# A change to a kernel

A Trainium2 kernel in raw Bass. Each change is traced through the code before it is run; then its result is given, and at the end why.

## The inputs

From the reference program:

~~~python
kernel_name = 'mk_gnn_preln_d1_gnn_r64_e48b2e'
_drawn_inputs = setup_inputs
def setup_inputs(seed: int=0):
    np.random.seed(seed)
    _w = jnp.asarray
    def _rec_inputs():
        import jax
        import jax.numpy as jnp
        _gk = jax.random.key(seed)
        x = -0.0005121 + 1.001 * jax.random.normal(jax.random.fold_in(_gk, 1), (100000, 64), jnp.float32)
        src = jax.random.randint(jax.random.fold_in(_gk, 2), (25000,), 0, 100000, jnp.int32)
        dst = jax.random.randint(jax.random.fold_in(_gk, 3), (25000,), 0, 100000, jnp.int32)
        _o = jnp.argsort(dst, stable=True)
        src = src[_o]
        dst = dst[_o]
        edge_attr_64 = -6.74381e-05 + 0.999835 * jax.random.normal(jax.random.fold_in(_gk, 11), (25000, 64), jnp.float32)
        return (x, src, dst, edge_attr_64)
    x, src, dst, edge_attr_64 = _rec_inputs()
    def _L0_gnn_setup():
        import jax, jax.numpy as jnp
        import numpy as np
        N_NODES = 50000
        N_EDGES = 1250000
        D_NODE = 64
        D_EDGE = 64
        M_OUT = 64
        U_OUT = 64
        key = jax.random.key(seed)
        k1, k2, k3, k4, k5, k6 = jax.random.split(key, 6)
        H = jax.random.normal(k1, (N_NODES, D_NODE), dtype=jnp.float32)
        Xe = jax.random.normal(k2, (N_EDGES, D_EDGE), dtype=jnp.float32)
        id_Xe = jax.random.randint(k3, (2, N_EDGES), 0, N_NODES, dtype=jnp.int64)
        M_W = jax.random.normal(k4, (M_OUT, D_NODE + D_EDGE), dtype=jnp.float32) * 0.05
        M_b = jnp.zeros((M_OUT,), dtype=jnp.float32)
        U_W = jax.random.normal(k5, (U_OUT, D_NODE + M_OUT), dtype=jnp.float32) * 0.05
        U_b = jnp.zeros((U_OUT,), dtype=jnp.float32)
        return {'H': H, 'Xe': Xe, 'id_Xe': id_Xe, 'M_W': M_W, 'M_b': M_b, 'U_W': U_W, 'U_b': U_b}
    _L0_gnn_all = _L0_gnn_setup()
    _L0_gnn_in = {k: v for k, v in _L0_gnn_all.items() if k in ('M_W', 'M_b', 'U_W', 'U_b')}
    del _L0_gnn_all
    return {'x': x, 'src': src, 'dst': dst, 'edge_attr_64': edge_attr_64, 'L0_gnn_M_W': _L0_gnn_in['M_W'], 'L0_gnn_M_b': _L0_gnn_in['M_b'], 'L0_gnn_U_W': _L0_gnn_in['U_W'], 'L0_gnn_U_b': _L0_gnn_in['U_b']}
def setup_inputs(seed=0):
    import zlib
    import numpy as np
    out = dict(_drawn_inputs(seed))
    spreads = {'L0_gnn_M_b': (0.0, 0.741), 'L0_gnn_U_b': (0.0, 0.1)}
    factors = {}
    for name, (base, spread) in spreads.items():
        noise = np.random.default_rng([zlib.crc32(name.encode()), seed]).standard_normal(out[name].shape)
        drawn = base * np.exp(spread * noise) if base else spread * noise
        out[name] = jnp.asarray(drawn.astype(out[name].dtype))
    for name, factor in factors.items():
        out[name] = (out[name] * factor).astype(out[name].dtype)
    return out
~~~

## The kernel

This version passes the check below. Parts that the changes do not touch are left out, as marked.

~~~python
import concourse.bass as bass
from concourse import mybir
from concourse.alu_op_type import AluOpType as ALU
from contextlib import ExitStack
F32 = mybir.dt.float32
I32 = mybir.dt.int32
ACT = mybir.ActivationFunctionType
AX = mybir.AxisListType
P = 128
D = 64
EPS = 1e-5
def gnn_kernel(nc, x, src, dst, edge_attr, M_W, M_b, U_W, U_b, out):
    N = x.shape[0]
    E = src.shape[0]
    G = 8
    GROUP = 2 * P
    CHUNK = G * GROUP
    CHUNKS = N // CHUNK
    HEAD = N - CHUNKS * CHUNK
    HEAD_G = HEAD // GROUP
    HEAD_P = (HEAD - HEAD_G * GROUP) // 2
    R = 2 * G
    HALF = R // 2 * D
    NX = 4
    PAIRS = CHUNKS // 2
    assert CHUNKS % NX == 0 and HEAD % 2 == 0
    J = 8
    BLOCK = P * J
    BLOCKS = -(-E // BLOCK)
    REST_P = (E - (BLOCKS - 1) * BLOCK) // J
    LAG = 3
    assert REST_P * J == E - (BLOCKS - 1) * BLOCK and BLOCKS % 2 == 1 and LAG % 2 == 1
    assert PAIRS - 1 + 2 == BLOCKS and (BLOCKS - LAG - 2) % 2 == 0
    HALF_AT, NODE_AT, YW = 2 * D, 2 * D + 1, 2 * D + 4
    WINDOW = 112
    TILES = -(-E // P)
    FAR = 1 << 20
    FINE = 200
    COARSE = E // FINE
    Q = (CHUNKS + 1) * G // 4
    assert COARSE * FINE == E and COARSE <= P and Q <= P
    ctx = ExitStack()
    with ctx:
        def sb(name, shape, dt=F32):
            return ctx.enter_context(nc.sbuf_tensor(name, shape, dt))
        given = []
        def sem(name, n=0):
            s = ctx.enter_context(nc.semaphore(name))
            if n:
                given.append((s, n))
            return s
        def over(s, n):
            return n + sum(g for t, g in given if t is s)
        messages = nc.dram_tensor("messages", [BLOCKS * BLOCK, YW], F32, kind="Internal").ap()
        table = nc.dram_tensor("table", [(CHUNKS + 1) * CHUNK, D], F32, kind="Internal").ap()
        first_dram = nc.dram_tensor("first_dram", [4 * Q], I32, kind="Internal").ap()
# ... lines 57 to 65 left out
        MH, ME, UH, UZ = range(4)
# ... lines 67 to 88 left out
        unfit_sum = sb("unfit_sum", [P, 1])
        general = sb("general", [1, 1], I32)
        xs = [sb(f"xs{k}", [P, R, D]) for k in range(NX)]
        win = [sb(f"win{k}", [P, G, YW]) for k in range(NX)]
        xc = [sb(f"xc{k}", [P, R, D]) for k in range(2)]
        sq = sb("sq", [P, R, D])
        total = sb("total", [P, R])
        var = sb("var", [P, R])
        dev = sb("dev", [P, R])
        rdev = sb("rdev", [P, R])
        base = sb("base", [P, 1])
        hit = [sb(f"hit{k}", [P, G, P]) for k in range(2)]
        hT = [sb(f"hT{k}", [P, 2, HALF]) for k in range(2)]
        res = [sb(f"res{k}", [P, R, D]) for k in range(2)]
        src_all = sb("src_all", [P, BLOCKS, J], I32)
        dst_all = sb("dst_all", [P, BLOCKS, J], I32)
        half_i = sb("half_i", [P, BLOCKS, J], I32)
        odd_i = sb("odd_i", [P, BLOCKS, J], I32)
        number_all = sb("number_all", [P, BLOCKS, J, 2])
# ... lines 108 to 133 left out
        bank = [ctx.enter_context(nc.psum_tensor(f"bank{k}", [P, 512], F32)) for k in range(8)]
        turned = bank[0:2]
        pre = [bank[2:4], bank[4:6]]
# ... lines 137 to 200 left out
        t_written = sem("t_written")
        x_loaded = [sem(f"x_loaded{k}") for k in range(NX)]
        win_loaded = [sem(f"win_loaded{k}") for k in range(NX)]
        n_total = sem("n_total")
        n_centred = sem("n_centred")
        n_squared = sem("n_squared")
        n_var = sem("n_var", 1)
        n_dev = sem("n_dev")
        n_rdev = sem("n_rdev")
        n_h = sem("n_h")
        n_base = sem("n_base")
        hit_ready = sem("hit_ready")
        n_turned = sem("n_turned", 4)
        hT_ready = sem("hT_ready", 2)
        pre_ready = sem("pre_ready", 8)
        res_ready = sem("res_ready", 4)
        stored = [sem(f"stored{k}", 16) for k in range(2)]
        def node_rows(t, begin):
            return t[bass.ds(begin, CHUNK), :].rearrange("(g p i) d -> p g (i d)", g=G, i=2)
        def by_group(tile):
            return tile[:].rearrange("p (g i) d -> p g (i d)", i=2)
        def spread(stat, n):
            return stat[:].unsqueeze(2).to_broadcast([P, n, D])
        def pair_of(tile, q):
            return tile[:, 2 * q:2 * q + 2, :].rearrange("p i d -> p (i d)")
        def edges(i, m):
            return 2 * i + m, m % 2, i + m // 2
        def chunk(i, m):
            return NX * i + m, m
        def turns(i, m):
            return i + m // NX
        def chunk_begin(i, m):
            return 0 if isinstance(i, int) and NX * i + m == CHUNKS else HEAD + (NX * i + m) * CHUNK
        def wait_alone(engine, s, value):
            engine.wait_ge(s, value)
            engine.sem_inc(went, 1)
        def both_ways(engine, fast, slow):
            engine.wait_ge(general_ready, 1)
            unfits = engine.value_load(general[0:1, 0:1], min_val=0, max_val=1)
            with engine.If(unfits == 0):
                fast()
            with engine.Else():
                slow()
        def blocks_alone(engine, step):
            with engine.Fori(0, (BLOCKS - LAG) // 2) as i:
                for k in range(2):
                    step(*edges(i, LAG + k))
        def pairs(engine, pair, windows):
            def block_of(i, m):
                there = windows and not (isinstance(i, int) and LAG + 2 * i + m // 2 >= BLOCKS)
                return edges(i, LAG + m // 2) if there else None
            pair(0, 0, block_of(0, 0), None, windows)
            loops = (BLOCKS - LAG - 1) // 2
            with engine.Fori(0, loops) as i:
                for m in (2, 4):
                    pair(i, m, block_of(i, m), block_of(i, m - 2), windows)
            for j in range(2 * loops + 1, PAIRS):
                pair(0, 2 * j, block_of(0, 2 * j), block_of(0, 2 * j - 2), windows)
            pair(0, CHUNKS, None, None, windows)
        block = ctx.enter_context(nc.Block())
        @block.sync
        def _(sp):
            for s, n in given:
                sp.sem_inc(s, n)
            def by_edge(dram, b, n, m=P):
                return dram[b * BLOCK:b * BLOCK + n * m * J].rearrange("(b p j) -> p b j", p=m, j=J)
            def load_edges(b, k, t, n=P):
                if t is not None:
                    wait_alone(sp, e_turned, b - 1)
                sp.dma_start(ea[k][:n, :, :], edge_attr[bass.ds(b * BLOCK, n * J), :].rearrange("(p j) d -> p j d", j=J)).then_inc(ea_loaded[k], 16)
# ... lines 271 to 277 left out
            for dram, tile in ((src, src_all), (dst, dst_all)):
                sp.dma_start(tile[:REST_P, BLOCKS - 1:BLOCKS, :], by_edge(dram, BLOCKS - 1, 1, REST_P)).then_inc(index_loaded[1], 16)
            sp.wait_ge(weight_cleared, 1)
            for w, (m, at) in enumerate([(M_W, 0), (M_W, D), (U_W, 0), (U_W, D)]):
# ... lines 282 to 303 left out
            def load_windows(i, m):
                n, _ = chunk(i, m)
                if isinstance(i, int) and n == CHUNKS:
                    slots = (BLOCKS // 2 + 1, BLOCKS // 2)
                else:
                    slots = i + (m // 2 + 1) // 2 + 1, i + (m // 2 + 2) // 2
                for k in range(2):
                    wait_alone(sp, ys_stored[k], over(ys_stored[k], 16 * slots[k]))
                wait_alone(sp, pre_ready, over(pre_ready, 2 * (n - 3)))
                _, starts = nc.values_load_multi_w_load_instructions(first_row[0:1, bass.ds(n * G, G)], engines=[sp.engine], min_val=0, max_val=E)
                for g in range(G):
                    sp.dma_start(win[m % NX][:WINDOW, g, :], messages[bass.ds(starts[g], WINDOW), :]).then_inc(win_loaded[m % NX], 16)
            def fast():
                def edges_and_windows(i, m, next_block, last):
                    if next_block:
                        b, k, t = next_block
                        load_edges(b, k, t, REST_P if last else P)
                    load_windows(i, m)
                    load_windows(i, m + 1)
                sp.wait_ge(bias_rows, 16 * 2 * NX)
                loops = (BLOCKS - 1 - LAG - 2) // 2 - 1
                edges_and_windows(0, 0, None, False)
# ... lines 326 to 331 left out
                load_windows(0, CHUNKS)
            def slow():
                with sp.Fori(0, (BLOCKS - LAG - 3) // 2 ) as i:
                    for k in range(2):
                        load_edges(*edges(i, LAG + 2 + k))
                for b in range(LAG + 2 + 2 * ((BLOCKS - LAG - 3) // 2), BLOCKS):
                    load_edges(*edges(0, b), REST_P if b == BLOCKS - 1 else P)
                sp.wait_ge(bias_ready, 1)
                for c in range(CHUNKS + 1):
                    sp.dma_start(table[c * CHUNK:(c + 1) * CHUNK, :].rearrange("(p r) d -> p (r d)", p=P), node_bias[:]).then_inc(table_filled, 16)
                sp.wait_ge(ys_stored[0], over(ys_stored[0], 16 * (BLOCKS // 2 + 1)))
                sp.wait_ge(ys_stored[1], over(ys_stored[1], 16 * (BLOCKS // 2)))
                sp.wait_ge(table_filled, 16 * (CHUNKS + 1))
                sp.dma_start(yt[:], messages[0:P, :]).then_inc(y_loaded, 16)
                with sp.Fori(1, TILES) as t:
                    wait_alone(sp, t_written, 16 * t)
                    sp.dma_start(yt[:], messages[bass.ds(t * P, P), :]).then_inc(y_loaded, 16)
                sp.wait_ge(t_written, 16 * TILES)
                sp.wait_ge(bias_rows, 16 * 2 * NX)
                def load_table(i, m):
                    n, _ = chunk(i, m)
                    wait_alone(sp, pre_ready, over(pre_ready, 2 * (n - 3)))
                    sp.dma_start(win[m % NX][:, :, 0:2 * D], node_rows(table, chunk_begin(i, m))).then_inc(win_loaded[m % NX], 16)
                with sp.Fori(0, CHUNKS // NX) as i:
                    for m in range(NX):
                        load_table(i, m)
                load_table(0, CHUNKS)
            both_ways(sp, fast, slow)
        @block.gpsimd
        def _(pool):
            nc.gpsimd.memset(src_all[:], 0).then_inc(index_cleared, 1)
            nc.gpsimd.memset(dst_all[:], FAR).then_inc(index_cleared, 1)
            nc.gpsimd.memset(weight_in[:], 0.0).then_inc(weight_cleared, 1)
            nc.gpsimd.iota(column[:], pattern=[[1, P]], base=0, channel_multiplier=0, allow_small_or_imprecise_dtypes=True).then_inc(const_ready, 1)
            nc.gpsimd.iota(row[:], pattern=[[0, 1]], base=0, channel_multiplier=1, allow_small_or_imprecise_dtypes=True).then_inc(const_ready, 1)
            nc.gpsimd.iota(begin_i[:], pattern=[[GROUP, 5]], base=HEAD, channel_multiplier=4 * GROUP).then_inc(plan_const, 1)
            nc.gpsimd.iota(allowed_i[:], pattern=[[0, 2]], base=0, channel_multiplier=1).then_inc(plan_const, 1)
            def gather(b, k, t, used=True):
                if used:
                    wait_alone(pool, gathered[k], 16 * J * t)
                nc.gpsimd.tensor_copy(src_i[k][:], src_all[:, b, :] if isinstance(b, int) else src_all[:, bass.ds(b, 1), :].rearrange("p b j -> p (b j)")).then_inc(src_ready, 1)
                if used:
                    wait_alone(pool, g_centred, b - 1)
                wait_alone(pool, src_ready, b + 1)
                for j in range(J):
                    pool.indirect_dma_start(out=xg[k][:, j, :], out_offset=None, in_=x[:, :],
                                            in_offset=bass.IndirectOffsetOnAxis(ap=src_i[k][:, j:j + 1], axis=0)).then_inc(gathered[k], 16)
            pool.wait_ge(index_loaded[0], 32)
            gather(*edges(0, 0), False)
            nc.gpsimd.iota(slot[:], pattern=[[P, G], [1, P]], base=0, channel_multiplier=0, allow_small_or_imprecise_dtypes=True).then_inc(const_ready, 1)
            gather(*edges(0, 1), False)
            pool.wait_ge(coarse_ready, 1)
            for s in range(5):
                pool.indirect_dma_start(out=fine[:Q, s, :], out_offset=None, in_=dst.rearrange("(r c) -> r c", c=FINE),
                                        in_offset=bass.IndirectOffsetOnAxis(ap=coarse_i[:Q, s:s + 1], axis=0)).then_inc(fine_loaded, 16)
            gather(*edges(0, 2))
            pool.wait_ge(index_loaded[1], 64)
            with pool.Fori(0, (BLOCKS - LAG) // 2) as i:
                for k in range(2):
                    gather(*edges(i, LAG + k))
            def slow():
                nc.gpsimd.memset(t_old[:], 0.0).then_inc(t_cleared, 1)
                pool.wait_ge(t_cleared, 1)
                with pool.Fori(0, TILES) as t:
                    wait_alone(pool, y_read, t + 1)
                    pool.indirect_dma_start(out=t_old[:], out_offset=None, in_=table[:, :],
                                            in_offset=bass.IndirectOffsetOnAxis(ap=read_i[:], axis=0),
                                            bounds_check=N - 1, oob_is_err=False).then_inc(t_read, 16)
                    wait_alone(pool, t_summed, t + 1)
                    wait_alone(pool, y_write, t + 1)
                    pool.indirect_dma_start(out=table[:, :], out_offset=bass.IndirectOffsetOnAxis(ap=write_i[:], axis=0),
                                            in_=t_new[:], in_offset=None,
                                            bounds_check=N - 1, oob_is_err=False).then_inc(t_written, 16)
            both_ways(pool, lambda: None, slow)
        @block.vector
        def _(dve):
            dve.wait_ge(const_ready, 2)
            nc.vector.tensor_scalar(ident[:], column[:], row[:], None, ALU.is_equal).then_inc(ident_ready, 1)
            nc.vector.memset(eps_t[:], EPS).then_inc(ident_ready, 1)
            nc.vector.memset(ones[:], 1.0).then_inc(ident_ready, 1)
            nc.vector.tensor_scalar(below[:], column[:], row[:], None, ALU.is_lt).then_inc(ident_ready, 1)
            for k in range(2):
                nc.vector.memset(hit[k][:], 1.0).then_inc(ident_ready, 1)
# ... lines 415 to 419 left out
            def step(instruction):
                steps.append(instruction.then_inc(plan_step, 1))
                dve.wait_ge(plan_step, len(steps))
            def number_blocks(b, n):
                part = slice(b, b + n)
                step(nc.vector.tensor_single_scalar(half_i[:, part, :], dst_all[:, part, :], 1, ALU.logical_shift_right))
                step(nc.vector.tensor_single_scalar(odd_i[:, part, :], dst_all[:, part, :], 1, ALU.bitwise_and))
                step(nc.vector.tensor_copy(number_all[:, part, :, 0:1], half_i[:, part, :].unsqueeze(3)))
                step(nc.vector.tensor_copy(number_all[:, part, :, 1:2], dst_all[:, part, :].unsqueeze(3)))
                step(nc.vector.tensor_scalar(side_all[:, part, :, 0:1], odd_i[:, part, :].unsqueeze(3), -1.0, 1.0, ALU.mult, ALU.add))
                step(nc.vector.tensor_copy(side_all[:, part, :, 1:2], odd_i[:, part, :].unsqueeze(3)))
            def edge_centre(b, k, t):
                dve.wait_ge(gathered[k], 16 * J * (t + 1))
                nc.vector.tensor_reduce(total_g[:], xg[k][:], AX.X, ALU.add).then_inc(g_total, 1)
                dve.wait_ge(ys_stored[k], over(ys_stored[k], 16 * t))
                nc.vector.tensor_copy(ys[k][:, :, HALF_AT:NODE_AT + 1], number_all[:, bass.ds(b, 1), :, :].rearrange("p b j c -> p (b j) c")).then_inc(g_number, 1)
                nc.vector.tensor_copy(side[k][:], side_all[:, bass.ds(b, 1), :, :].rearrange("p b j c -> p (b j) c")).then_inc(g_side, 1)
                dve.wait_ge(g_total, b + 1)
                dve.wait_ge(h_turned, over(h_turned, b))
                nc.vector.scalar_tensor_tensor(out=hg[:], in0=spread(total_g, J), scalar=-1.0 / D, in1=xg[k][:],
                                               op0=ALU.mult, op1=ALU.add).then_inc(g_centred, 1)
            def edge_variance(b, k, t):
                dve.wait_ge(g_squared, b + 1)
                nc.vector.tensor_reduce(var_g[:], sqg[:], AX.X, ALU.add).then_inc(g_var, 1)
            def edge_scale(b, k, t):
                dve.wait_ge(g_dev, b + 1)
                nc.vector.reciprocal(rdev_g[:], dev_g[:]).then_inc(g_rdev, 1)
                dve.wait_ge(g_rdev, b + 1)
                nc.vector.tensor_tensor(hg[:], hg[:], spread(rdev_g, J), ALU.mult).then_inc(g_h, 1)
            def edge_norm(b, k, t):
                edge_centre(b, k, t)
                edge_variance(b, k, t)
                edge_scale(b, k, t)
# ... lines 453 to 470 left out
            def plan_end():
# ... lines 472 to 482 left out
                step(nc.vector.tensor_scalar(unfit[:Q, 2:6], wide[:Q], float(WINDOW), None, ALU.is_gt))
                nc.vector.tensor_reduce(unfit_sum[:], unfit[:, 0:6], AX.X, ALU.max).then_inc(unfit_ready, 1)
                dve.wait_ge(unfit_counted, 1)
                nc.vector.tensor_scalar(general[:], pb[0:1, 0:1], 1.0, None, ALU.min).then_inc(general_ready, 1)
            dve.wait_ge(index_loaded[0], 32)
            number_blocks(0, LAG)
# ... lines 489 to 501 left out
            def centre(i, m):
                n, _ = chunk(i, m)
                dve.wait_ge(x_loaded[m % NX], 16 * (turns(i, m) + 1))
                nc.vector.tensor_reduce(total[:], xs[m % NX][:], AX.X, ALU.add).then_inc(n_total, 1)
                dve.wait_ge(n_total, n + 1)
                dve.wait_ge(n_turned, over(n_turned, 2 * n - 2))
                nc.vector.scalar_tensor_tensor(out=xc[m % 2][:], in0=spread(total, R), scalar=-1.0 / D, in1=xs[m % NX][:],
                                               op0=ALU.mult, op1=ALU.add).then_inc(n_centred, 1)
            def find_hits(i, m):
                n, _ = chunk(i, m)
                odd = isinstance(i, int) and n == CHUNKS
                dve.wait_ge(win_loaded[m % NX], 16 * G * (turns(i, m) + 1))
                dve.wait_ge(pre_ready, over(pre_ready, 2 * n - 2))
                dve.wait_ge(n_base, n + 1)
                nc.vector.scalar_tensor_tensor(out=hit[m % 2][:WINDOW], in0=slot[:WINDOW], scalar=0.0 if odd else base[:WINDOW, 0:1],
                                               in1=win[m % NX][:WINDOW, :, HALF_AT:HALF_AT + 1].to_broadcast([WINDOW, G, P]),
                                               op0=ALU.add, op1=ALU.is_equal).then_inc(hit_ready, 1)
                if not odd:
                    dve.wait_ge(hit_ready, n + 1)
                    nc.vector.tensor_scalar(base[:], base[:], float(CHUNK // 2), None, ALU.add).then_inc(n_base, 1)
            def variance(i, m):
                n, _ = chunk(i, m)
                dve.wait_ge(n_squared, n + 1)
                nc.vector.tensor_reduce(var[:], sq[:], AX.X, ALU.add).then_inc(n_var, 1)
            def scale(i, m):
                n, _ = chunk(i, m)
                dve.wait_ge(n_dev, n + 1)
                nc.vector.reciprocal(rdev[:], dev[:]).then_inc(n_rdev, 1)
                dve.wait_ge(n_rdev, n + 1)
                nc.vector.tensor_tensor(xc[m % 2][:], xc[m % 2][:], spread(rdev, R), ALU.mult).then_inc(n_h, 1)
            def finish(i, m):
                n, _ = chunk(i, m)
                dve.wait_ge(stored[m % 2], over(stored[m % 2], 16 * (2 * i + m // 2)))
                for h in range(2):
                    dve.wait_ge(pre_ready, over(pre_ready, 2 * n + h + 1))
                    half = slice(h * G, (h + 1) * G)
                    nc.vector.scalar_tensor_tensor(out=res[m % 2][:, half, :], in0=pre[m % 2][h][:].rearrange("p (r d) -> p r d", d=D),
                                                   scalar=0.0, in1=xs[m % NX][:, half, :], op0=ALU.max, op1=ALU.add).then_inc(res_ready, 1)
            def pair(i, m, b, prev, windows):
                begins = isinstance(i, int) and m == 0
                centre(i, m)
                if b:
                    edge_centre(*b)
                if windows:
                    find_hits(i, m)
                variance(i, m)
                if b:
                    edge_variance(*b)
                if not begins:
                    finish(i, m - 2)
                scale(i, m)
                if b:
                    edge_scale(*b)
                if isinstance(i, int) and m == CHUNKS:
                    finish(i, m - 1)
                    finish(i, m)
                    return
                centre(i, m + 1)
                if windows:
                    find_hits(i, m + 1)
                variance(i, m + 1)
                if not begins:
                    finish(i, m - 1)
                scale(i, m + 1)
            def slow():
                blocks_alone(dve, edge_norm)
                with dve.Fori(0, TILES) as t:
                    dve.wait_ge(y_loaded, 16 * t + 16)
                    nc.vector.tensor_copy(dcol[:], yt[:, NODE_AT:NODE_AT + 1].to_broadcast([P, P])).then_inc(y_cols, 1)
                    nc.vector.tensor_copy(read_i[:], yt[:, NODE_AT:NODE_AT + 1]).then_inc(y_read, 1)
                    dve.wait_ge(y_rows, t + 1)
                    nc.vector.tensor_scalar(same[:], pa[:, 0:P], yt[:, NODE_AT:NODE_AT + 1], None, ALU.is_equal).then_inc(y_same, 1)
                    dve.wait_ge(y_same, t + 1)
                    nc.vector.tensor_tensor(earlier[:], same[:], below[:], ALU.mult).then_inc(y_earlier, 1)
                    dve.wait_ge(y_earlier, t + 1)
                    nc.vector.tensor_reduce(n_before[:], earlier[:], AX.X, ALU.add).then_inc(y_before, 1)
                    dve.wait_ge(y_before, t + 1)
                    nc.vector.tensor_scalar(at_f[:], n_before[:], 0.0, float(FAR), ALU.is_gt, ALU.mult).then_inc(y_at, 1)
                    dve.wait_ge(y_at, t + 1)
                    nc.vector.tensor_tensor(write_i[:], at_f[:], yt[:, NODE_AT:NODE_AT + 1], ALU.add).then_inc(y_write, 1)
                    dve.wait_ge(y_sum, t + 1)
                    dve.wait_ge(t_read, 16 * t + 16)
                    nc.vector.tensor_tensor(t_half[:], pb[:, 0:D], t_old[:], ALU.add).then_inc(t_halfway, 1)
                    dve.wait_ge(t_halfway, t + 1)
                    nc.vector.tensor_tensor(t_new[:], pb[:, D:2 * D], t_half[:], ALU.add).then_inc(t_summed, 1)
                pairs(dve, pair, False)
            both_ways(dve, lambda: pairs(dve, pair, True), slow)
        @block.scalar
        def _(act):
            act.wait_ge(ident_ready, 9)
            act.wait_ge(bias_loaded, 48)
            def edge_square(b, k, t):
                act.wait_ge(g_centred, b + 1)
                nc.scalar.activation(sqg[:], hg[:], ACT.Square, scale=D ** -0.5).then_inc(g_squared, 1)
            def edge_features(b, k, t):
                act.wait_ge(e_turned, b + 1)
                nc.scalar.copy(eaT[:], pa[:, :]).then_inc(eaT_ready, 1)
            def edge_deviation(b, k, t):
                act.wait_ge(g_var, b + 1)
                nc.scalar.activation(dev_g[:], var_g[:], ACT.Sqrt, bias=eps_t[:]).then_inc(g_dev, 1)
            def edge_relu(b, k, t):
                act.wait_ge(h_turned, over(h_turned, b + 1))
                nc.scalar.activation(hgT[:], pa[:, :], ACT.Relu).then_inc(hgT_ready, 1)
            def edge_message(b, k, t):
                act.wait_ge(g_msg, b + 1)
                nc.scalar.activation(msgT[:], pa[:, :], ACT.Relu, bias=msg_bias[:]).then_inc(msgT_ready, 1)
            def edge_rows(b, k, t, s):
                if s == 0:
                    act.wait_ge(g_update, b + 1)
                    act.wait_ge(g_side, b + 1)
                    act.wait_ge(ys_stored[k], over(ys_stored[k], 16 * t))
                for j in range(J):
                    done = nc.scalar.activation(ys[k][:, j, s * D:(s + 1) * D], pb[:, j * D:(j + 1) * D], ACT.Identity, scale=side[k][:, j, s:s + 1])
                done.then_inc(ys_ready, 1)
            def edge_store(b, k, t):
                act.wait_ge(ys_ready, over(ys_ready, 2 * b + 2))
                act.wait_ge(g_number, b + 1)
                act.dma_start(messages[bass.ds(b * BLOCK, BLOCK), :].rearrange("(p j) d -> p j d", j=J), ys[k][:]).then_inc(ys_stored[k], 16)
            def edge_copies(b, k, t):
                for part in (edge_features, edge_square, edge_deviation, edge_relu, edge_message):
                    part(b, k, t)
                for s in range(2):
                    edge_rows(b, k, t, s)
                edge_store(b, k, t)
            for b in range(LAG):
                edge_copies(*edges(0, b))
            def square(i, m):
                n, _ = chunk(i, m)
                act.wait_ge(n_centred, n + 1)
                act.wait_ge(n_var, over(n_var, n))
                nc.scalar.activation(sq[:], xc[m % 2][:], ACT.Square, scale=D ** -0.5).then_inc(n_squared, 1)
            def deviation(i, m):
                n, _ = chunk(i, m)
                act.wait_ge(n_var, over(n_var, n + 1))
                nc.scalar.activation(dev[:], var[:], ACT.Sqrt, bias=eps_t[:]).then_inc(n_dev, 1)
            def relu(i, m):
                n, _ = chunk(i, m)
                act.wait_ge(pre_ready, over(pre_ready, 2 * (n - 1)))
                for h in range(2):
                    act.wait_ge(n_turned, over(n_turned, 2 * n + h + 1))
                    nc.scalar.activation(hT[m % 2][:, h, :], turned[h][:], ACT.Relu).then_inc(hT_ready, 1)
            def store(i, m):
                n, _ = chunk(i, m)
                act.wait_ge(res_ready, over(res_ready, 2 * n + 2))
                act.dma_start(node_rows(out, chunk_begin(i, m)), by_group(res[m % 2])).then_inc(stored[m % 2], 16)
                if not (isinstance(i, int) and n + NX > CHUNKS):
                    act.dma_start(by_group(xs[m % NX]), node_rows(x, chunk_begin(i, m + NX))).then_inc(x_loaded[m % NX], 16)
            def pair(i, m, b, prev, windows):
                begins = isinstance(i, int) and m == 0
                if not begins:
                    relu(i, m - 1)
                if b:
                    edge_features(*b)
                square(i, m)
                if b:
                    edge_square(*b)
                if prev:
                    edge_rows(*prev, 0)
                deviation(i, m)
                if b:
                    edge_deviation(*b)
                if prev:
                    edge_rows(*prev, 1)
                    edge_store(*prev)
                if not begins:
                    store(i, m - 2)
                relu(i, m)
                if isinstance(i, int) and m == CHUNKS:
                    store(i, m - 1)
                    act.wait_ge(res_ready, over(res_ready, 2 * CHUNKS + 2))
                    act.dma_start(out[0:HEAD_G * GROUP, :].rearrange("(g p i) d -> p g (i d)", g=HEAD_G, i=2),
                                  by_group(res[0])[:, 0:HEAD_G, :]).then_inc(stored[0], 16)
                    act.dma_start(out[HEAD_G * GROUP:HEAD, :].rearrange("(p i) d -> p (i d)", i=2),
                                  by_group(res[0])[:HEAD_P, HEAD_G, :]).then_inc(stored[0], 16)
                    act.wait_ge(stored[0], over(stored[0], 16 * (CHUNKS // 2 + 2)))
                    act.wait_ge(stored[1], over(stored[1], 16 * (CHUNKS // 2)))
                    return
                if b:
                    edge_relu(*b)
                square(i, m + 1)
                if b:
                    edge_message(*b)
                deviation(i, m + 1)
                if not begins:
                    store(i, m - 1)
            def slow():
                blocks_alone(act, edge_copies)
                pairs(act, pair, False)
            both_ways(act, lambda: pairs(act, pair, True), slow)
        @block.tensor
        def _(pe):
            pe.wait_ge(ident_ready, 9)
            pe.wait_ge(weight_loaded, 16 * 8)
            for w in range(4):
                last = nc.tensor.transpose(pa[:, w * P:(w + 1) * P], weight_in[:, w, :], ident[:])
            last.then_inc(weight_turned, 1)
            pe.wait_ge(plan_cols, 1)
            nc.tensor.transpose(pb[:, 0:COARSE], dcol[:COARSE, :], ident[:COARSE, :COARSE]).then_inc(plan_turned, 1)
            pe.wait_ge(weight_ready, 1)
            pe.wait_ge(coarse_ready, 1)
            def edge_turn_features(b, k, t):
                pe.wait_ge(ea_loaded[k], 16 * (t + 1))
                pe.wait_ge(msgT_ready, over(msgT_ready, b))
                for q in range(J // 2):
                    done = nc.tensor.transpose(pa[:, q * P:(q + 1) * P], pair_of(ea[k], q), ident[:])
                done.then_inc(e_turned, 1)
            def edge_turn_rows(b, k, t):
                pe.wait_ge(g_h, b + 1)
                pe.wait_ge(eaT_ready, b + 1)
                for q in range(J // 2):
                    done = nc.tensor.transpose(pa[:, q * P:(q + 1) * P], pair_of(hg, q), ident[:])
                done.then_inc(h_turned, 1)
            def edge_message(b, k, t):
                pe.wait_ge(hgT_ready, b + 1)
                nc.tensor.matmul(pa[:, :], weight[:, MH, :], hgT[:], start=True, stop=False)
                nc.tensor.matmul(pa[:, :], weight[:, ME, :], eaT[:], start=False, stop=True).then_inc(g_msg, 1)
            def edge_update(b, k, t):
                pe.wait_ge(msgT_ready, over(msgT_ready, b + 1))
                pe.wait_ge(ys_ready, over(ys_ready, 2 * b))
                for q in range(J // 2):
                    done = nc.tensor.matmul(pb[:, q * P:(q + 1) * P], msgT[:, q * P:(q + 1) * P], weight[:, UZ, :], start=True, stop=True)
                done.then_inc(g_update, 1)
            def edge_products(b, k, t):
                for part in (edge_turn_features, edge_turn_rows, edge_message, edge_update):
                    part(b, k, t)
            edge_products(*edges(0, 0))
            edge_products(*edges(0, 1))
            pe.wait_ge(unfit_ready, 1)
            pe.wait_ge(ys_ready, over(ys_ready, 2 * 2))
            nc.tensor.matmul(pb[0:1, 0:1], unfit_sum[:], ones[:], start=True, stop=True).then_inc(unfit_counted, 1)
            pe.wait_ge(general_ready, 1)
            edge_products(*edges(0, 2))
            def turn_rows(i, m):
                n, _ = chunk(i, m)
                pe.wait_ge(n_h, n + 1)
                for h in range(2):
                    pe.wait_ge(hT_ready, over(hT_ready, 2 * n - 1 + h))
                    for q in range(G // 2):
                        done = nc.tensor.transpose(turned[h][:, q * P:(q + 1) * P], pair_of(xc[m % 2], h * G // 2 + q), ident[:])
                    done.then_inc(n_turned, 1)
            def products(i, m, windows, halves=(0, 1)):
                n, _ = chunk(i, m)
                if windows:
                    pe.wait_ge(hit_ready, n + 1)
                else:
                    pe.wait_ge(win_loaded[m % NX], 16 * (turns(i, m) + 1))
                for h in halves:
                    pe.wait_ge(hT_ready, over(hT_ready, 2 * n + h + 1))
                    pe.wait_ge(res_ready, over(res_ready, 2 * n - 3 + h))
                    for q in range(G // 2):
                        g = h * G // 2 + q
                        part = pre[m % 2][h][:, q * P:(q + 1) * P]
                        nc.tensor.matmul(part, hT[m % 2][:, h, q * P:(q + 1) * P], weight[:, UH, :], start=True, stop=False)
                        if windows:
                            done = nc.tensor.matmul(part, hit[m % 2][:WINDOW + 1, g, :], win[m % NX][:WINDOW + 1, g, 0:2 * D], start=False, stop=True)
                        else:
                            done = nc.tensor.matmul(part, ident[:], win[m % NX][:, g, 0:2 * D], start=False, stop=True)
                    done.then_inc(pre_ready, 1)
            def pair(i, m, b, prev, windows):
                if b:
                    edge_turn_features(*b)
                if not (isinstance(i, int) and m == 0):
                    products(i, m - 1, windows)
                turn_rows(i, m)
                if b:
                    edge_turn_rows(*b)
                products(i, m, windows, (0,))
                if b:
                    edge_message(*b)
                products(i, m, windows, (1,))
                if isinstance(i, int) and m == CHUNKS:
                    return
                if b:
                    edge_update(*b)
                turn_rows(i, m + 1)
            def slow():
                blocks_alone(pe, edge_products)
                with pe.Fori(0, TILES) as t:
                    pe.wait_ge(y_cols, t + 1)
                    nc.tensor.transpose(pa[:, 0:P], dcol[:], ident[:]).then_inc(y_rows, 1)
                    pe.wait_ge(y_same, t + 1)
                    nc.tensor.matmul(pb[:, 0:2 * D], same[:], yt[:, 0:2 * D], start=True, stop=True).then_inc(y_sum, 1)
                pairs(pe, pair, False)
            both_ways(pe, lambda: pairs(pe, pair, True), slow)
_INS = ["x", "src", "dst", "edge_attr_64", "L0_gnn_M_W", "L0_gnn_M_b", "L0_gnn_U_W", "L0_gnn_U_b"]
def kernel(**inputs):
# ... lines 788 to 792 left out
    for name in _INS:
        a = _np.ascontiguousarray(inputs[name])
        arrays[f"in_{name}"] = a
        args.append(nc.dram_tensor(f"in_{name}", a.shape, mybir.dt.from_np(a.dtype), kind="ExternalInput").ap())
    out = nc.dram_tensor("out_dram", inputs["x"].shape, F32, kind="ExternalOutput").ap()
# ... lines 798 to 801 left out
~~~

## The check

Each version is built for the chip and then run in the instruction-level simulator with its race detector on. The run must end, and the outputs must be finite and agree with the reference within bounds. A version can fail by a data race, a semaphore race, a deadlock, NaN or inf, wrong values, a read of memory that it has not written, or a refusal by the build. The simulator fills memory that was never written with NaN and refuses most reads of bytes that still belong to an earlier tile.

## Change 1, to the kernel above

~~~diff
--- before.py
+++ after.py
@@ -95,7 +95,7 @@
         total = sb("total", [P, R])
         var = sb("var", [P, R])
         dev = sb("dev", [P, R])
-        rdev = sb("rdev", [P, R])
+        rdev = [sb(f"rdev{k}", [P, R]) for k in range(2)]
         base = sb("base", [P, 1])
         hit = [sb(f"hit{k}", [P, G, P]) for k in range(2)]
         hT = [sb(f"hT{k}", [P, 2, HALF]) for k in range(2)]
@@ -207,13 +207,15 @@
         n_var = sem("n_var", 1)
         n_dev = sem("n_dev")
         n_rdev = sem("n_rdev")
-        n_h = sem("n_h")
+        n_h = sem("n_h", 2)
         n_base = sem("n_base")
         hit_ready = sem("hit_ready")
         n_turned = sem("n_turned", 4)
         hT_ready = sem("hT_ready", 2)
         pre_ready = sem("pre_ready", 8)
-        res_ready = sem("res_ready", 4)
+        relu_ready = sem("relu_ready", 2)
+        res_ready = [sem("res_ready0", 2), sem("res_ready1")]
+        pre_read = [res_ready[0], relu_ready]
         stored = [sem(f"stored{k}", 16) for k in range(2)]
         def node_rows(t, begin):
             return t[bass.ds(begin, CHUNK), :].rearrange("(g p i) d -> p g (i d)", g=G, i=2)
@@ -229,6 +231,8 @@
             return NX * i + m, m
         def turns(i, m):
             return i + m // NX
+        def before(i, m):
+            return 2 * i + m // 2
         def chunk_begin(i, m):
             return 0 if isinstance(i, int) and NX * i + m == CHUNKS else HEAD + (NX * i + m) * CHUNK
         def wait_alone(engine, s, value):
@@ -366,16 +370,20 @@
             nc.gpsimd.iota(row[:], pattern=[[0, 1]], base=0, channel_multiplier=1, allow_small_or_imprecise_dtypes=True).then_inc(const_ready, 1)
             nc.gpsimd.iota(begin_i[:], pattern=[[GROUP, 5]], base=HEAD, channel_multiplier=4 * GROUP).then_inc(plan_const, 1)
             nc.gpsimd.iota(allowed_i[:], pattern=[[0, 2]], base=0, channel_multiplier=1).then_inc(plan_const, 1)
-            def gather(b, k, t, used=True):
+            def gather_begin(b, k, t, used=True):
                 if used:
                     wait_alone(pool, gathered[k], 16 * J * t)
                 nc.gpsimd.tensor_copy(src_i[k][:], src_all[:, b, :] if isinstance(b, int) else src_all[:, bass.ds(b, 1), :].rearrange("p b j -> p (b j)")).then_inc(src_ready, 1)
                 if used:
                     wait_alone(pool, g_centred, b - 1)
                 wait_alone(pool, src_ready, b + 1)
-                for j in range(J):
+            def gather_rows(b, k, t, columns=range(J)):
+                for j in columns:
                     pool.indirect_dma_start(out=xg[k][:, j, :], out_offset=None, in_=x[:, :],
                                             in_offset=bass.IndirectOffsetOnAxis(ap=src_i[k][:, j:j + 1], axis=0)).then_inc(gathered[k], 16)
+            def gather(b, k, t, used=True):
+                gather_begin(b, k, t, used)
+                gather_rows(b, k, t)
             pool.wait_ge(index_loaded[0], 32)
             gather(*edges(0, 0), False)
             nc.gpsimd.iota(slot[:], pattern=[[P, G], [1, P]], base=0, channel_multiplier=0, allow_small_or_imprecise_dtypes=True).then_inc(const_ready, 1)
@@ -386,10 +394,37 @@
                                         in_offset=bass.IndirectOffsetOnAxis(ap=coarse_i[:Q, s:s + 1], axis=0)).then_inc(fine_loaded, 16)
             gather(*edges(0, 2))
             pool.wait_ge(index_loaded[1], 64)
-            with pool.Fori(0, (BLOCKS - LAG) // 2) as i:
-                for k in range(2):
-                    gather(*edges(i, LAG + k))
+            gather(*edges(0, LAG))
+            def scale(i, m):
+                n, _ = chunk(i, m)
+                pool.wait_ge(n_rdev, n + 1)
+                nc.gpsimd.tensor_tensor(xc[m % 2][:], xc[m % 2][:], spread(rdev[m % 2], R), ALU.mult).then_inc(n_h, 1)
+            def add_rows(i, m):
+                for h in range(2):
+                    half = slice(h * G, (h + 1) * G)
+                    pool.wait_ge(relu_ready, over(relu_ready, 2 * before(i, m) + h + 1))
+                    nc.gpsimd.tensor_tensor(res[m % 2][:, half, :], res[m % 2][:, half, :], xs[m % NX][:, half, :], ALU.add).then_inc(res_ready[1], 1)
+            def pair(i, m, b, prev, windows):
+                if b and not (isinstance(i, int) and b[0] == BLOCKS - 1):
+                    later = edges(i, LAG + 1 + m // 2)
+                    gather_begin(*later)
+                    gather_rows(*later, range(J // 2))
+                else:
+                    later = None
+                scale(i, m)
+                if not (isinstance(i, int) and m == 0):
+                    add_rows(i, m - 1)
+                if isinstance(i, int) and m == CHUNKS:
+                    return
+                if later:
+                    gather_rows(*later, range(J // 2, J))
+                scale(i, m + 1)
             def slow():
+                alone = BLOCKS - LAG - 1
+                with pool.Fori(0, alone // 2) as i:
+                    for k in range(2):
+                        gather(*edges(i, LAG + 1 + k))
+                gather(*edges(0, BLOCKS - 1))
                 nc.gpsimd.memset(t_old[:], 0.0).then_inc(t_cleared, 1)
                 pool.wait_ge(t_cleared, 1)
                 with pool.Fori(0, TILES) as t:
@@ -402,7 +437,8 @@
                     pool.indirect_dma_start(out=table[:, :], out_offset=bass.IndirectOffsetOnAxis(ap=write_i[:], axis=0),
                                             in_=t_new[:], in_offset=None,
                                             bounds_check=N - 1, oob_is_err=False).then_inc(t_written, 16)
-            both_ways(pool, lambda: None, slow)
+                pairs(pool, pair, False)
+            both_ways(pool, lambda: pairs(pool, pair, True), slow)
         @block.vector
         def _(dve):
             dve.wait_ge(const_ready, 2)
@@ -523,46 +559,41 @@
                 n, _ = chunk(i, m)
                 dve.wait_ge(n_squared, n + 1)
                 nc.vector.tensor_reduce(var[:], sq[:], AX.X, ALU.add).then_inc(n_var, 1)
-            def scale(i, m):
+            def inverse(i, m):
                 n, _ = chunk(i, m)
                 dve.wait_ge(n_dev, n + 1)
-                nc.vector.reciprocal(rdev[:], dev[:]).then_inc(n_rdev, 1)
-                dve.wait_ge(n_rdev, n + 1)
-                nc.vector.tensor_tensor(xc[m % 2][:], xc[m % 2][:], spread(rdev, R), ALU.mult).then_inc(n_h, 1)
+                dve.wait_ge(n_h, over(n_h, n - 1))
+                nc.vector.reciprocal(rdev[m % 2][:], dev[:]).then_inc(n_rdev, 1)
             def finish(i, m):
                 n, _ = chunk(i, m)
-                dve.wait_ge(stored[m % 2], over(stored[m % 2], 16 * (2 * i + m // 2)))
+                dve.wait_ge(stored[0], over(stored[0], 16 * before(i, m)))
                 for h in range(2):
                     dve.wait_ge(pre_ready, over(pre_ready, 2 * n + h + 1))
                     half = slice(h * G, (h + 1) * G)
-                    nc.vector.scalar_tensor_tensor(out=res[m % 2][:, half, :], in0=pre[m % 2][h][:].rearrange("p (r d) -> p r d", d=D),
-                                                   scalar=0.0, in1=xs[m % NX][:, half, :], op0=ALU.max, op1=ALU.add).then_inc(res_ready, 1)
+                    nc.vector.scalar_tensor_tensor(out=res[0][:, half, :], in0=pre[0][h][:].rearrange("p (r d) -> p r d", d=D),
+                                                   scalar=0.0, in1=xs[m % NX][:, half, :], op0=ALU.max, op1=ALU.add).then_inc(res_ready[0], 1)
             def pair(i, m, b, prev, windows):
-                begins = isinstance(i, int) and m == 0
                 centre(i, m)
                 if b:
                     edge_centre(*b)
+                variance(i, m)
                 if windows:
                     find_hits(i, m)
-                variance(i, m)
                 if b:
                     edge_variance(*b)
-                if not begins:
+                inverse(i, m)
+                if not (isinstance(i, int) and m == 0):
                     finish(i, m - 2)
-                scale(i, m)
                 if b:
                     edge_scale(*b)
                 if isinstance(i, int) and m == CHUNKS:
-                    finish(i, m - 1)
                     finish(i, m)
                     return
                 centre(i, m + 1)
                 if windows:
                     find_hits(i, m + 1)
                 variance(i, m + 1)
-                if not begins:
-                    finish(i, m - 1)
-                scale(i, m + 1)
+                inverse(i, m + 1)
             def slow():
                 blocks_alone(dve, edge_norm)
                 with dve.Fori(0, TILES) as t:
@@ -640,9 +671,15 @@
                 for h in range(2):
                     act.wait_ge(n_turned, over(n_turned, 2 * n + h + 1))
                     nc.scalar.activation(hT[m % 2][:, h, :], turned[h][:], ACT.Relu).then_inc(hT_ready, 1)
+            def last_relu(i, m):
+                n, _ = chunk(i, m)
+                act.wait_ge(stored[1], over(stored[1], 16 * before(i, m)))
+                for h in range(2):
+                    act.wait_ge(pre_ready, over(pre_ready, 2 * n + h + 1))
+                    nc.scalar.activation(res[1][:, h * G:(h + 1) * G, :], pre[1][h][:].rearrange("p (r d) -> p r d", d=D), ACT.Relu).then_inc(relu_ready, 1)
             def store(i, m):
                 n, _ = chunk(i, m)
-                act.wait_ge(res_ready, over(res_ready, 2 * n + 2))
+                act.wait_ge(res_ready[m % 2], over(res_ready[m % 2], 2 * before(i, m) + 2))
                 act.dma_start(node_rows(out, chunk_begin(i, m)), by_group(res[m % 2])).then_inc(stored[m % 2], 16)
                 if not (isinstance(i, int) and n + NX > CHUNKS):
                     act.dma_start(by_group(xs[m % NX]), node_rows(x, chunk_begin(i, m + NX))).then_inc(x_loaded[m % NX], 16)
@@ -664,11 +701,12 @@
                     edge_rows(*prev, 1)
                     edge_store(*prev)
                 if not begins:
+                    last_relu(i, m - 1)
                     store(i, m - 2)
                 relu(i, m)
                 if isinstance(i, int) and m == CHUNKS:
                     store(i, m - 1)
-                    act.wait_ge(res_ready, over(res_ready, 2 * CHUNKS + 2))
+                    act.wait_ge(res_ready[0], over(res_ready[0], 2 * (CHUNKS // 2) + 2))
                     act.dma_start(out[0:HEAD_G * GROUP, :].rearrange("(g p i) d -> p g (i d)", g=HEAD_G, i=2),
                                   by_group(res[0])[:, 0:HEAD_G, :]).then_inc(stored[0], 16)
                     act.dma_start(out[HEAD_G * GROUP:HEAD, :].rearrange("(p i) d -> p (i d)", i=2),
@@ -733,7 +771,7 @@
             edge_products(*edges(0, 2))
             def turn_rows(i, m):
                 n, _ = chunk(i, m)
-                pe.wait_ge(n_h, n + 1)
+                pe.wait_ge(n_h, over(n_h, n + 1))
                 for h in range(2):
                     pe.wait_ge(hT_ready, over(hT_ready, 2 * n - 1 + h))
                     for q in range(G // 2):
@@ -747,7 +785,7 @@
                     pe.wait_ge(win_loaded[m % NX], 16 * (turns(i, m) + 1))
                 for h in halves:
                     pe.wait_ge(hT_ready, over(hT_ready, 2 * n + h + 1))
-                    pe.wait_ge(res_ready, over(res_ready, 2 * n - 3 + h))
+                    pe.wait_ge(pre_read[m % 2], over(pre_read[m % 2], 2 * before(i, m) - 1 + h))
                     for q in range(G // 2):
                         g = h * G // 2 + q
                         part = pre[m % 2][h][:, q * P:(q + 1) * P]
~~~

### Trace

1. Hunks in order.
   - `rdev` becomes two `[P, R]` tiles. `n_h` gets a start of 2. `res_ready` splits by parity (2 given, 0 given). `relu_ready` is new with 2 given, and `pre_read` picks one by parity.
   - `before(i, m)` is new.
   - Pool: `gather` is split in two. Block 3 is gathered ahead, and later blocks inside a Pool `pair` with `scale` and `add_rows`. The slow path gathers blocks 4..24 and then runs pairs.
   - Vector: `scale` becomes `inverse`, `finish` handles even chunks only, and for the first chunk of a pair `find_hits` goes after `variance`.
   - Scalar: `last_relu` writes `res[1]` from `pre[1]` (banks 4, 5). `store` uses the split semaphores.
   - Tensor: waits are changed in `turn_rows` and `products`.

2. Constants: CHUNKS=48, HEAD=1696, BLOCKS=25, REST_P=53, LAG=3, PAIRS=24. `pairs` makes pair 0, then the loop i=0..9 with m=2,4 (chunks 2..40), then 42, 44, 46, then 48. Blocks: pair 0 has 3, the loop has 2i+4 and 2i+5 (up to 23), pair 42 has 24, and 44 on have none.

3. Is every block gathered once? `later = edges(i, LAG + 1 + m // 2)`. Pair 0 gives block 4, k=0, t=2. Loop m=2 gives 2i+5, k=1, t=i+2. Loop m=4 gives 2i+6, k=0, t=i+3. At i=9 these are 23 and 24. At chunk 42, `b[0] == BLOCKS - 1` stops it. Together with 0..3 that is 0..24. In the slow path alone=21, so the loop gives 4..23 and the last line 24.

4. Gather reuse: block 5 waits `gathered[1]` at 16*8*2 (blocks 1 and 3 landed, so `src_i[1]` is free) and `g_centred` at 4 (block 3 centred, so `xg[1]` is free). Each `gathered[k]` full count is reached before the next batch on k is issued, because `g_centred` follows the Vector wait on that count. Splitting the eight columns changes neither count nor order.

5. `rdev` and `xc`. `inverse(n)` waits `over(n_h, n - 1)`, which is n+1 with the given 2, so chunks 0..n-2 are scaled and `rdev[n%2]` is free. At n=0 it wants 1, at n=1 it wants 2; the single given increment meets both. Can a Pool increment stand in for the given one? `scale(0)` follows `n_rdev` 1, which follows the wait for at least 1, so SP's increment comes first. Pool's write of `xc` follows Square through n_squared, n_var, n_dev and n_rdev. PE reads after `over(n_h, n + 1)` = n+3, i.e. n+1 scales. `centre(n+2)` overwrites after `n_turned` of n.

6. `dev` lost the self-wait on `n_rdev`. Can `deviation(n+1)` overwrite `dev` while the reciprocal of n reads it? `deviation(n+1)` waits `n_var` n+2 counts plus the given one, raised by `variance(n+1)`, queued behind `inverse(n)` on Vector. The Trainium skill's PSUM page calls that queue strict FIFO, and its Vector page says the next op does not start until the pipe is empty, except for instructions that are not held. The reciprocal is 16 elements; centre's reduce and elementwise pass over 1024 elements and the `n_squared` wait lie between. The write waits for the later instruction's completion. Nothing earlier on the same queue remains reading.

7. `var`: `variance(n+1)` writes it after `inverse(n)` waited `n_dev` n+1, so `deviation(n)` has read it. `sq` is guarded by `over(n_var, n)` unchanged.

8. PSUM reuse. Even n: the last reader of `pre[0][h]` is `finish(n-2)`, count 2*(n/2-1)+h+1, which equals `2 * before - 1 + h`. Odd n: the same formula on `relu_ready`. At before=0 the waits are 1 and 2, met by the given 2. At n=40, before is 20, so 39+h real increments. The first real increment of each follows `pre_ready`, which follows PE's waits on it, so no mixture can meet a wait. ACT reads banks 4 and 5 after each half's `pre_ready`; PE rewrites them only after `relu_ready`.

9. `res[1]`. `last_relu(n)` waits `over(stored[1], 16 * before)`. For n=5 (i=1, m=1) before is 2, stores of chunks 1 and 3, both issued at the ends of earlier ACT pairs. Chunk 47 has before 23. `add_rows` waits `2 * before + h + 1` on the same half, then adds `xs[m % NX]`. `store` of an odd chunk waits `res_ready[1]` at 2*before+2, with none given. Is `xs` reloaded under Pool's read? The reload in `store` follows that wait, so no. The input's arrival reaches Pool through the centring chain.

10. `res[0]`: `finish(i, m-2)` uses `stored[0]` at 16*before. `finish(0, 48)` wants 24 real stores; chunk 46 is stored by `store(i, m - 2)` in ACT's last pair. The final waits are `res_ready[0]` at 2*24+2, `stored[0]` with 24+2 transfers and `stored[1]` with 24. All agree.

11. Is there a cycle? Middle pair j. Pool: the gather needs block j+2 centred (Vector pair j-1). `scale(2j)` needs `inverse(2j)`, which needs ACT `deviation(2j)`, placed before `last_relu`. `add_rows(2j-1)` needs `last_relu(2j-1)`, which needs PE `products(2j-1)`. That comes before `turn_rows(2j)` and needs `relu(2j-1)`, first in ACT's pair, on chunk 2j-1, scaled by Pool in pair j-1. ACT `store(2j-2)` needs `finish(2j-2)`, which lies behind `inverse(2j)`, needing only scales to 2j-2. `products(2j)` needs that same finish.

12. Second half of pair j: `scale(2j+1)` needs `deviation(2j+1)`, behind `edge_relu` and `edge_message`. These need `edge_scale` and PE's edge turns, and of Pool's scales in this pair PE needs `scale(2j)` only. The second gather half precedes Pool's `scale(2j+1)` and is needed by Vector's next pair. ACT's closing `store(2j-1)` needs `add_rows`, already before it on Pool. No loop closes.

13. Window loads at m=2 want slots i+2 and i+1, blocks up to 2i+2, stored in ACT pair j-1, so the moved `find_hits` does not depend on the current pair's tail. Its hit reuse wait (products of n-2) stands, and `base` still waits `hit_ready`.

14. Last pair on Pool: `scale(48)`, `add_rows(47)`, return. PE and ACT expect exactly those. Pool operands are all SBUF, as the Trainium skill's GPSIMD page requires; ACT writes SBUF from PSUM. Successive Pool ops keep each partition on its own core, so the cross-core warning does not apply. Growth is 64 bytes per partition. ReLU then add gives the same values.

15. Weighing: no certain fault appears. The riskiest new access is Pool's in-place add into `res[1]` while reading `xs`; it is closed by `pool.wait_ge(relu_ready, ...)` and by `store` waiting on `res_ready[1]`. Residual doubt lies in the `dev` overwrite, resting on Vector's queue order, and in unprinted builder limits. The forecast is a pass.

Verdict before the run: it passes the check (chance of passing: 86 in 100).

### Result

The version passed the check.

## Why change 1 passed

A near version failed with a data race:

~~~text
RaceCondition: Single-core race (core 0)
READ(xc0) without proper synchronization with prior op WRITE(xc0) which is DVE instruction #72, but this READ is only synchronized with DVE instructions through #70.
Prior Instruction I-3685 : DVE TensorScalarPtr wait:S[n_turned]>=2 out=[dt.float32@xc0_set:[[1024, 128], [1, 1024]]] in=[dt.float32@total_set:[[16, 128], [1, 16], [0, 64]], -0.015625, dt.float32@xs0_set:[[1024, 128], [1, 1024]]] op0=AluOpType.mult reverse0=False op1=AluOpType.add reverse1=False apply_transpose=False is_tensor_scalar_addr=False is_scalar_tensor_tensor=True is_tensor_tensor_scan=False negate_second_output=False  update:S[n_centred]++1
[cut]
~~~

From that version to this one:

~~~diff
--- before.py
+++ after.py
@@ -772,5 +772,5 @@
             def turn_rows(i, m):
                 n, _ = chunk(i, m)
-                pe.wait_ge(n_h, n + 1)
+                pe.wait_ge(n_h, over(n_h, n + 1))
                 for h in range(2):
                     pe.wait_ge(hT_ready, over(hT_ready, 2 * n - 1 + h))
~~~

The easiest place to break is the hand-over of `xc` from Pool to the tensor engine. `n_h` now starts with 2 given increments, so that `inverse` can wait `over(n_h, n - 1)`: 1 for chunk 0 and 2 for chunk 1, both met by the given 2. Every other waiter on `n_h` must add the same 2. `pe.wait_ge(n_h, over(n_h, n + 1))` does: chunk 0 waits for 3, which only Pool's `scale(0, 0)` can supply. That scale follows `n_rdev`, which comes after the centring, Square and Sqrt of the same chunk.

The near version kept `n + 1`. Its chunk 0 wait was 1, met by the given increments before anything was centred. In `turn_rows(0, 0)` the `hT_ready` waits are 1 and 2, met by that semaphore's given 2, so they hold nothing back either. The message names the missing order: a READ of `xc0` against the DVE write with `wait:S[n_turned]>=2` and `update:S[n_centred]++1`, which is `centre` of chunk 0. The reader is likely the first transpose in `turn_rows`; the printed part does not name it.

The rule comes from the code: a given count must be in every threshold on that semaphore. Before the change `n_h` had no given count, so the plain `n + 1` was correct.

The trace in hindsight. The forecast was right. Step 5 decided it: it recounts the waits on `n_h` after the start of 2 and finds n+3 at the tensor engine, that is n+1 real scales, the exact line the near version lacked. The result settles, for the simulator, the `dev` doubt of step 6 and the unprinted builder limits; it says nothing about the chip, where step 6 rests on the Trainium skill's account of Vector queue order.

To carry over. When a semaphore gains given increments for one new waiter, recompute the threshold of every other wait on it for the first trip, and check that the given count alone cannot meet a wait that must see a real producer.
